# Layer-0 window mask for the running maxima: moved from identity matmuls on the tensor engine into the vector engine's max reduction

A Trainium2 kernel in raw Bass, reviewed for correctness before it was run.

## The reference

~~~python
import numpy as np
import jax
import jax.numpy as jnp
def _softmax(x, axis=-1):
    return jax.nn.softmax(x, axis=axis)
def _gelu(x):
    return jax.nn.gelu(x, approximate=True)
def _silu(x):
    return jax.nn.silu(x)
def _sigmoid(x):
    return jax.nn.sigmoid(x)
def _layernorm(x, axis=-1, eps=1e-05):
    m = jnp.mean(x, axis=axis, keepdims=True)
    v = jnp.var(x, axis=axis, keepdims=True)
    return (x - m) / jnp.sqrt(v + eps)
def _scatter_add(tgt, idx, src, axis=0):
    return tgt.at[idx].add(src)
def _segment_sum(src, seg, n):
    return jax.ops.segment_sum(src, seg, n)
kernel_name = 'mk_prb_d2_jaxref_r8_19a2d9'
def setup_inputs(seed: int=0):
    np.random.seed(seed)
    _w = jnp.asarray
    def _L0_attn_setup():
        import jax, jax.numpy as jnp
        import numpy as np
        N_HEAD = 16
        WINDOW = 128
        CAUSAL = False
        def _window_attention(x, w_in, b_in, w_out, b_out):
            B, T, D = x.shape
            H = N_HEAD
            hd = D // H
            scale = 1.0 / jnp.sqrt(jnp.float32(hd))
            qkv = jnp.einsum('btd,ed->bte', x, w_in) + b_in
            q, k, v = jnp.split(qkv, 3, axis=-1)
            q = q.reshape(B, T, H, hd).transpose(0, 2, 1, 3)
            k = k.reshape(B, T, H, hd).transpose(0, 2, 1, 3)
            v = v.reshape(B, T, H, hd).transpose(0, 2, 1, 3)
            scores = jnp.einsum('bhqd,bhkd->bhqk', q, k) * scale
            idx = jnp.arange(T)
            diff = idx[:, None] - idx[None, :]
            if CAUSAL:
                allowed = (diff >= 0) & (diff <= WINDOW)
            else:
                allowed = jnp.abs(diff) <= WINDOW
            NEG = jnp.float32(-1e+30)
            scores = jnp.where(allowed[None, None, :, :], scores, NEG)
            attn = jax.nn.softmax(scores, axis=-1)
            ctx = jnp.einsum('bhqk,bhkd->bhqd', attn, v)
            ctx = ctx.transpose(0, 2, 1, 3).reshape(B, T, D)
            out = jnp.einsum('btd,ed->bte', ctx, w_out) + b_out
            return x + out
        key = jax.random.key(seed)
        ks = jax.random.split(key, 5)
        B, T, D = (1, 512, 128)
        x = jax.random.normal(ks[0], (B, T, D), dtype=jnp.float32)
        w_in = jax.random.normal(ks[1], (3 * D, D), dtype=jnp.float32) * 0.02
        b_in = jax.random.normal(ks[2], (3 * D,), dtype=jnp.float32) * 0.02
        w_out = jax.random.normal(ks[3], (D, D), dtype=jnp.float32) * 0.02
        b_out = jax.random.normal(ks[4], (D,), dtype=jnp.float32) * 0.02
        return {'x': x, 'w_in': w_in, 'b_in': b_in, 'w_out': w_out, 'b_out': b_out}
    _L0_attn_in = _L0_attn_setup()
    def _L0_ffn_setup():
        import jax, jax.numpy as jnp
        import numpy as np
        B, S, IN, OUT = (4, 1024, 128, 128)
        EPS = 1e-06
        def _xla_quantized_matmul(x2d, weight_q, weight_scale):
            amax = jnp.max(jnp.abs(x2d), axis=-1, keepdims=True)
            x_scale = jnp.maximum(amax, EPS) / 127.0
            x_q = jnp.clip(jnp.round(x2d / x_scale), -128, 127).astype(jnp.int8)
            acc = jax.lax.dot_general(x_q, weight_q, (((1,), (1,)), ((), ())), preferred_element_type=jnp.int32)
            return acc.astype(jnp.float32) * x_scale * weight_scale[None, :]
        key = jax.random.key(seed)
        k1, k2, k3, k4 = jax.random.split(key, 4)
        x = jax.random.normal(k1, (B, S, IN), dtype=jnp.float32)
        weight_q = jax.random.randint(k2, (OUT, IN), -128, 128, dtype=jnp.int32).astype(jnp.int8)
        weight_scale = jax.random.uniform(k3, (OUT,), dtype=jnp.float32, minval=0.001, maxval=0.01)
        bias = jax.random.normal(k4, (OUT,), dtype=jnp.float32) * 0.01
        return {'x': x, 'weight_q': weight_q, 'weight_scale': weight_scale, 'bias': bias}
    _L0_ffn_in = _L0_ffn_setup()
    def _L1_attn_setup():
        import jax, jax.numpy as jnp
        import numpy as np
        D_MODEL = 128
        key = jax.random.key(seed)
        ks = jax.random.split(key, 7)
        B, S, D = (8, 256, D_MODEL)
        sc = 1.0 / np.sqrt(D)
        return {'inputs': jax.random.normal(ks[0], (B, S, D), dtype=jnp.float32), 'Wk': jax.random.normal(ks[1], (D, D), dtype=jnp.float32) * sc, 'bk': jax.random.normal(ks[2], (D,), dtype=jnp.float32) * 0.01, 'Wq': jax.random.normal(ks[3], (D, D), dtype=jnp.float32) * sc, 'bq': jax.random.normal(ks[4], (D,), dtype=jnp.float32) * 0.01, 'Wv': jax.random.normal(ks[5], (D, D), dtype=jnp.float32) * sc, 'bv': jax.random.normal(ks[6], (D,), dtype=jnp.float32) * 0.01}
    _L1_attn_in = _L1_attn_setup()
    def _L1_ffn_setup():
        import jax, jax.numpy as jnp
        import numpy as np
        DIM = 128
        HIDDEN = 256
        N_EXPERTS = 8
        TOP_K = 2
        EPS = 1e-06
        def rms_norm(x, scale, eps=EPS):
            ms = jnp.mean(jnp.square(x.astype(jnp.float32)), axis=-1, keepdims=True)
            s = scale.astype(jnp.float32) * jax.lax.rsqrt(ms + eps)
            return x * s.astype(x.dtype)
        def moe_linear(xf, ids, W):
            E = W.shape[0]
            out = jnp.zeros((xf.shape[0], W.shape[1]), dtype=xf.dtype)
            for e in range(E):
                out = out + jnp.where((ids == e)[:, None], xf @ W[e].T, 0.0)
            return out
        key = jax.random.key(seed)
        k1, k2, k3, k4 = jax.random.split(key, 4)
        x = jax.random.normal(k1, (4, 512, DIM), dtype=jnp.float32)
        norm_scale = jnp.ones((DIM,), dtype=jnp.float32)
        w_router = jax.random.normal(k2, (N_EXPERTS, DIM), dtype=jnp.float32) / np.sqrt(DIM)
        lim_up = np.sqrt(6.0 / (DIM + 2 * HIDDEN))
        w_up = jax.random.uniform(k3, (N_EXPERTS, 2 * HIDDEN, DIM), dtype=jnp.float32, minval=-lim_up, maxval=lim_up)
        lim_dn = np.sqrt(6.0 / (HIDDEN + DIM))
        w_down = jax.random.uniform(k4, (N_EXPERTS, DIM, HIDDEN), dtype=jnp.float32, minval=-lim_dn, maxval=lim_dn)
        return {'x': x, 'norm_scale': norm_scale, 'w_router': w_router, 'w_up': w_up, 'w_down': w_down}
    _L1_ffn_in = _L1_ffn_setup()
    _d = {'L0_attn_x': _L0_attn_in['x'], 'L0_attn_w_in': _L0_attn_in['w_in'], 'L0_attn_b_in': _L0_attn_in['b_in'], 'L0_attn_w_out': _L0_attn_in['w_out'], 'L0_attn_b_out': _L0_attn_in['b_out'], 'L0_ffn_weight_q': _L0_ffn_in['weight_q'], 'L0_ffn_weight_scale': _L0_ffn_in['weight_scale'], 'L0_ffn_bias': _L0_ffn_in['bias'], 'L1_attn_Wk': _L1_attn_in['Wk'], 'L1_attn_bk': _L1_attn_in['bk'], 'L1_attn_Wq': _L1_attn_in['Wq'], 'L1_attn_bq': _L1_attn_in['bq'], 'L1_attn_Wv': _L1_attn_in['Wv'], 'L1_attn_bv': _L1_attn_in['bv'], 'L1_ffn_norm_scale': _L1_ffn_in['norm_scale'], 'L1_ffn_w_router': _L1_ffn_in['w_router'], 'L1_ffn_w_up': _L1_ffn_in['w_up'], 'L1_ffn_w_down': _L1_ffn_in['w_down']}
    _x0 = _d['L0_attn_x']
    _d['L0_attn_x'] = jax.random.normal(jax.random.fold_in(jax.random.key(seed), 1), (8, 512, 128), dtype=_x0.dtype)
    del _x0
    return _d
def reference(L0_attn_x, L0_attn_w_in, L0_attn_b_in, L0_attn_w_out, L0_attn_b_out, L0_ffn_weight_q, L0_ffn_weight_scale, L0_ffn_bias, L1_attn_Wk, L1_attn_bk, L1_attn_Wq, L1_attn_bq, L1_attn_Wv, L1_attn_bv, L1_ffn_norm_scale, L1_ffn_w_router, L1_ffn_w_up, L1_ffn_w_down):
    def _L0_attn_ref(x, w_in, b_in, w_out, b_out):
        import jax, jax.numpy as jnp
        import numpy as np
        N_HEAD = 16
        WINDOW = 128
        CAUSAL = False
        def _window_attention(x, w_in, b_in, w_out, b_out):
            B, T, D = x.shape
            H = N_HEAD
            hd = D // H
            scale = 1.0 / jnp.sqrt(jnp.float32(hd))
            qkv = jnp.einsum('btd,ed->bte', x, w_in) + b_in
            q, k, v = jnp.split(qkv, 3, axis=-1)
            q = q.reshape(B, T, H, hd).transpose(0, 2, 1, 3)
            k = k.reshape(B, T, H, hd).transpose(0, 2, 1, 3)
            v = v.reshape(B, T, H, hd).transpose(0, 2, 1, 3)
            scores = jnp.einsum('bhqd,bhkd->bhqk', q, k) * scale
            idx = jnp.arange(T)
            diff = idx[:, None] - idx[None, :]
            if CAUSAL:
                allowed = (diff >= 0) & (diff <= WINDOW)
            else:
                allowed = jnp.abs(diff) <= WINDOW
            NEG = jnp.float32(-1e+30)
            scores = jnp.where(allowed[None, None, :, :], scores, NEG)
            attn = jax.nn.softmax(scores, axis=-1)
            ctx = jnp.einsum('bhqk,bhkd->bhqd', attn, v)
            ctx = ctx.transpose(0, 2, 1, 3).reshape(B, T, D)
            out = jnp.einsum('btd,ed->bte', ctx, w_out) + b_out
            return x + out
        return _window_attention(x, w_in, b_in, w_out, b_out)
    def _L0_ffn_ref(x, weight_q, weight_scale, bias):
        import jax, jax.numpy as jnp
        import numpy as np
        B, S, IN, OUT = (4, 1024, 128, 128)
        EPS = 1e-06
        def _xla_quantized_matmul(x2d, weight_q, weight_scale):
            amax = jnp.max(jnp.abs(x2d), axis=-1, keepdims=True)
            x_scale = jnp.maximum(amax, EPS) / 127.0
            x_q = jnp.clip(jnp.round(x2d / x_scale), -128, 127).astype(jnp.int8)
            acc = jax.lax.dot_general(x_q, weight_q, (((1,), (1,)), ((), ())), preferred_element_type=jnp.int32)
            return acc.astype(jnp.float32) * x_scale * weight_scale[None, :]
        orig_shape = x.shape
        x2d = x.reshape(-1, orig_shape[-1])
        out = _xla_quantized_matmul(x2d, weight_q, weight_scale)
        out = out.reshape(*orig_shape[:-1], out.shape[-1])
        out = out + bias
        return out
    def _L1_attn_ref(inputs, Wk, bk, Wq, bq, Wv, bv):
        import jax, jax.numpy as jnp
        import numpy as np
        D_MODEL = 128
        d = inputs.shape[-1]
        n = jnp.sqrt(jnp.asarray(d, dtype=jnp.float32))
        k = jnp.einsum('bsd,ed->bse', inputs, Wk) + bk
        q = jnp.einsum('bsd,ed->bse', inputs, Wq) + bq
        v = jnp.einsum('bsd,ed->bse', inputs, Wv) + bv
        scores = jnp.einsum('bqd,bkd->bqk', q, k) / n
        attn = jax.nn.softmax(scores, axis=1)
        out = jnp.einsum('bqk,bkd->bqd', attn, v) / n
        return out
    def _L1_ffn_ref(x, norm_scale, w_router, w_up, w_down):
        import jax, jax.numpy as jnp
        import numpy as np
        DIM = 128
        HIDDEN = 256
        N_EXPERTS = 8
        TOP_K = 2
        EPS = 1e-06
        def rms_norm(x, scale, eps=EPS):
            ms = jnp.mean(jnp.square(x.astype(jnp.float32)), axis=-1, keepdims=True)
            s = scale.astype(jnp.float32) * jax.lax.rsqrt(ms + eps)
            return x * s.astype(x.dtype)
        def moe_linear(xf, ids, W):
            E = W.shape[0]
            out = jnp.zeros((xf.shape[0], W.shape[1]), dtype=xf.dtype)
            for e in range(E):
                out = out + jnp.where((ids == e)[:, None], xf @ W[e].T, 0.0)
            return out
        B, S, D = x.shape
        skip = x
        xn = rms_norm(x, norm_scale)
        scores = (xn @ w_router.T).astype(jnp.float32)
        scores_topk, idx = jax.lax.top_k(scores, TOP_K)
        weights = jax.nn.softmax(scores_topk, axis=-1)
        xf = jnp.broadcast_to(xn[..., None, :], (B, S, TOP_K, D)).reshape(-1, D)
        ids = idx.reshape(-1)
        up = moe_linear(xf, ids, w_up)
        u, gate = jnp.split(up, 2, axis=-1)
        h = u * jax.nn.silu(gate)
        down = moe_linear(h, ids, w_down)
        down = down.reshape(B, S, TOP_K, D)
        out = jnp.sum(down * weights[..., None].astype(down.dtype), axis=-2)
        return out + skip
    x = L0_attn_x
    xn = _layernorm(x, axis=-1)
    x = x + _L0_attn_ref(xn, L0_attn_w_in, L0_attn_b_in, L0_attn_w_out, L0_attn_b_out) + _L0_ffn_ref(xn, L0_ffn_weight_q, L0_ffn_weight_scale, L0_ffn_bias)
    xn = _layernorm(x, axis=-1)
    x = x + _L1_attn_ref(xn, L1_attn_Wk, L1_attn_bk, L1_attn_Wq, L1_attn_bq, L1_attn_Wv, L1_attn_bv) + _L1_ffn_ref(xn, L1_ffn_norm_scale, L1_ffn_w_router, L1_ffn_w_up, L1_ffn_w_down)
    return x
_drawn_inputs = setup_inputs
def setup_inputs(seed=0):
    import zlib
    import numpy as np
    out = dict(_drawn_inputs(seed))
    spreads = {'L1_ffn_norm_scale': (1.0, 0.6)}
    factors = {'L0_attn_w_in': 8.0,
     'L0_attn_b_in': 8.0,
     'L0_attn_w_out': 8.0,
     'L0_attn_b_out': 8.0,
     'L0_ffn_bias': 25.61,
     'L1_attn_Wk': 8.0,
     'L1_attn_bk': 61.911,
     'L1_attn_Wq': 8.0,
     'L1_attn_bq': 200.0,
     'L1_attn_Wv': 8.0,
     'L1_attn_bv': 200.0}
    for name, (base, spread) in spreads.items():
        noise = np.random.default_rng([zlib.crc32(name.encode()), seed]).standard_normal(out[name].shape)
        drawn = base * np.exp(spread * noise) if base else spread * noise
        out[name] = jnp.asarray(drawn.astype(out[name].dtype))
    for name, factor in factors.items():
        out[name] = (out[name] * factor).astype(out[name].dtype)
    return out
~~~

## The kernel before

This version passed the check below.

Parts that the change does not touch are left out, as marked.

~~~python
from contextlib import ExitStack
import concourse.bass as bass
from concourse import mybir
F32 = mybir.dt.float32
BF16 = mybir.dt.bfloat16
I32 = mybir.dt.int32
U32 = mybir.dt.uint32
ALU = mybir.AluOpType
ACT = mybir.ActivationFunctionType
AX = mybir.AxisListType
P = 128
NB = 8
T = 512
NT = T // P
H = 16
HD = P // H
HG = 4
STEPS = H // HG
UNITS = 2 * NT
SLOTS = STEPS * UNITS
MAGIC = 12582912.0
NEG = -1e30
ONE_PAIR = 1.0 + 16256 / 2 ** 23
QTERMS = (0, 0, 0, 1, 1, 2)
KTERMS = (0, 1, 2, 0, 1, 0)
NTERM = len(QTERMS)
MROW = NTERM * HD
QRUNS = ((0, 3, 0), (3, 2, 1), (5, 1, 2))
KRUNS = ((0, 3), (3, 2), (5, 1))
NLOAD = 2 * (len(QRUNS) + len(KRUNS) + 1)
def window(t):
    lo, hi = max(0, t - 1), min(NT, t + 2)
    return lo * P, (hi - lo) * P
def piece_of(k):
    short, j = k % 2 == 0, k // 2
    return ((0, NT - 1) if short else (1, NT - 2))[j // HG], j % HG
def bank_of(step, n, banks):
    return banks[n % 2 if len(banks) == 2 else (2 * UNITS * step + n) % len(banks)]
def ahead(u, first):
    if first and u < UNITS // 2:
# ... lines 41 to 43 left out
    return h % 2 * (H // 2) + h // 2
def layer0(nc, ctx, x, w_inT, b_in, w_outT, b_out, wqT, wscale, fbias, x1_dram, buf, later):
    parts_dram = nc.dram_tensor("parts_dram", [NB + 1, 2, 3, P, T], BF16).ap()
    base_dram = nc.dram_tensor("base_dram", [NB + 1, P, NT, P], F32).ap()
    def sb(name, shape, dt=F32):
        return ctx.enter_context(nc.sbuf_tensor(name, shape, dt))
    def sem(name):
        return ctx.enter_context(nc.semaphore(name))
    w_in = sb("w_in", [P, 3 * P])
    w_out = sb("w_out", [P, P])
    wq8 = sb("wq8", [P, P // 4], mybir.dt.int32)
    wq = sb("wq", [P, P], BF16)
    b_col = sb("b_col", [P, 2])
    bq_col = sb("bq_col", [P, 1])
    bv_row = sb("bv_row", [P, P])
    ws_row = sb("ws_row", [P, P])
    bo_row = sb("bo_row", [P, P])
    fb_row = sb("fb_row", [P, P])
    bsum_row = sb("bsum_row", [P, P])
    ident = buf["ident"]
    ident16 = sb("ident16", [P, P], BF16)
    mask = sb("mask", [P, 2, P], BF16)
    mask_lo, mask_hi = mask[:, 0, :], mask[:, 1, :]
    mhalf = sb("mhalf", [P, NT])
    xb = sb("xb", [P, NT, P])
    stats = sb("stats", [P, NT, 6])
    mv = sb("mv", [P, NT, 2])
    veps = sb("veps", [P, NT])
    rstd = sb("rstd", [P, NT])
    xn = sb("xn", [P, NT, P])
    amax = sb("amax", [P, NT])
    xscale = sb("xscale", [P, NT])
    xrec = sb("xrec", [P, NT])
    t1 = sb("t1", [P, NT, P])
    t2 = sb("t2", [P, NT, P])
    xq = sb("xq", [P, NT, P], BF16)
    xqT = sb("xqT", [P, T], BF16)
    base0 = sb("base0", [P, NT, P])
    base1 = sb("base1", [P, NT, P])
    ffn = sb("ffn", [P, NT, P])
    base2 = sb("base2", [P, NT, P])
    base_r = sb("base_r", [P, NT, P])
    xnT = [sb(f"xnT{i}", [P, T]) for i in range(2)]
    qf, kf, rq, rk = (sb(n, [P, T]) for n in ("qf", "kf", "rq", "rk"))
# ... lines 88 to 91 left out
    Va = [sb(f"Va{i}", [P, NT, H, 32]) for i in range(2)]
    mneg = sb("mneg", [P, 2, NT * HG])
    mp = sb("mp", [P, 2, NT, 8], BF16)
    mT = sb("mT", [8, 2, T], BF16)
    Pb = sb("Pb", [P, NT, HG, 3 * P])
    cs = sb("cs", [P, HG, T])
    rec = sb("rec", [P, NT, H])
    ctxn = sb("ctxn", [P, NT, P])
    ctxT = sb("ctxT", [P, T])
    x1s, dma_x1 = buf["x1s"], buf["x1_stored"]
    A = [ctx.enter_context(nc.psum_tensor(f"A{i}", [P, 512], F32)) for i in range(2)]
    SB = [ctx.enter_context(nc.psum_tensor(f"SB{i}", [P, 2, 512], F32)) for i in range(2)]
    PV = ctx.enter_context(nc.psum_tensor("PV", [P, 512], F32))
    misc = ctx.enter_context(nc.psum_tensor("misc", [P, 512], F32))
# ... lines 106 to 108 left out
    names = """dma_w dma_x dma_base_r dma_base_w dma_pq dma_pk dma_stack dma_m dma_later pool_later
    pool_const pool_fill dve_fill pool_rs pool_ve pool_t1 pool_t2 pool_xq pool_b0 pool_b1 pool_b2 pool_rq pool_q3 pool_rk pool_k3
    pool_mask dve_const dve_bn dve_ag dve_xn dve_amax dve_xs dve_xr dve_ffn dve_max dve_mp dve_v dve_rec dve_ctx dve_x1
    act_bq act_xnT act_xqT act_qf act_q1 act_q2 act_kf act_k1 act_k2 act_exp act_pv act_mT act_ctxT
    pe_xnT pe_q pe_k pe_xqT pe_ffn pe_v pe_A pe_B pe_PV pe_mT pe_ctx pe_ctxT pe_out""".split()
    s = {n: sem(n) for n in names}
    (dma_w, dma_x, dma_base_r, dma_base_w, dma_pq, dma_pk, dma_stack, dma_m, dma_later, pool_later,
     pool_const, pool_fill, dve_fill, pool_rs, pool_ve, pool_t1, pool_t2, pool_xq, pool_b0, pool_b1, pool_b2,
     pool_rq, pool_q3, pool_rk, pool_k3,
     pool_mask, dve_const, dve_bn, dve_ag, dve_xn, dve_amax, dve_xs, dve_xr, dve_ffn, dve_max, dve_mp, dve_v,
     dve_rec, dve_ctx, dve_x1,
     act_bq, act_xnT, act_xqT, act_qf, act_q1, act_q2, act_kf, act_k1, act_k2, act_exp, act_pv, act_mT, act_ctxT,
     pe_xnT, pe_q, pe_k, pe_xqT, pe_ffn, pe_v, pe_A, pe_B, pe_PV, pe_mT, pe_ctx, pe_ctxT, pe_out) = (
        s[n] for n in names)
    NCONST = 8
    MASKS = (1, 3, 5, 6)
    NMASK = MASKS[-1]
    def batches(eng, body):
        body(0, 0, True, False)
        with eng.Fori(0, (NB - 2) // 2) as i:
            body(2 * i + 1, 1, False, False)
            body(2 * i + 2, 0, False, False)
        body(NB - 1, 1, False, True)
    block = ctx.enter_context(nc.Block())
    @block.sync
    def _(sp):
# ... lines 135 to 146 left out
        def load_q(g, pg):
            wait(dma_pq, 16 * (g + 1))
            for par in range(2):
                for n, count, part in QRUNS:
                    r0 = 64 * par + HD * n
                    src = parts_dram[g, 0, part].rearrange("(b d a) t -> b d (a t)", b=2, d=HD)[par]
                    sp.dma_start(Qs[pg][r0:r0 + count * HD, :, :].rearrange("r a t -> r (a t)"),
                                 src.unsqueeze(0).to_broadcast([count, HD, H // 2 * T])).then_inc(dma_stack, 16)
                r0 = 64 * par + MROW
                sp.dma_start(Qs[pg][r0:r0 + 2, :, :], Qs[pg][r0 + 2:r0 + 4, :, :]).then_inc(dma_stack, 16)
        def load_k(g, pg):
            wait(dma_pk, 16 * (g + 1))
            for par in range(2):
                for n, count in KRUNS:
                    r0 = 64 * par + HD * n
                    src = parts_dram[g, 1].rearrange("s (b d a) t -> b s d (a t)", b=2, d=HD)[par, 0:count]
                    heads = Ks[pg][r0:r0 + count * HD, par * H // 2:(par + 1) * H // 2, :]
                    sp.dma_start(heads.rearrange("r a t -> r (a t)"), src).then_inc(dma_stack, 16)
        def place_max(step, hg, pg):
            wait(act_mT, step + 1)
            if not (isinstance(step, int) and step == 0):
                wait(dma_m, 32 * step)
            for par in range(2):
                r0 = 64 * par + MROW
                sp.dma_start(Qs[pg][r0:r0 + 2, 2 * hg:2 * hg + 2, :],
                             mT[4 * par:4 * par + 4, hg % 2, :]).then_inc(dma_m, 16)
        sp.dma_start(xb[:], xv[0]).then_inc(dma_x, 16)
        sp.dma_start(w_in[:], w_inT).then_inc(dma_w, 16)
        sp.dma_start(w_out[:], w_outT).then_inc(dma_w, 16)
        sp.dma_start(wq8[:], wqT).then_inc(dma_w, 16)
        sp.dma_start(b_col[:], b_in[0:2 * P].rearrange("(c p) -> p c", p=P),
                     allow_slow_non_contiguous=True).then_inc(dma_w, 16)
        for row, src in ((bv_row, b_in[2 * P:3 * P]), (ws_row, wscale), (bo_row, b_out), (fb_row, fbias)):
            sp.dma_start(row[:], src.partition_broadcast(P)).then_inc(dma_w, 16)
# ... lines 181 to 224 left out
        batches(sp, body)
        wait(dma_x1, 16 * 2)
        for i in range(2):
            sp.dma_start(buf["xb"][i][:], x1v[i]).then_inc(dma_later, 16)
        for dst, src in later:
            sp.dma_start(dst[:], src).then_inc(dma_later, 16)
        wait(dve_x1, NB - 1)
        sp.dma_start(base_r[:], base_dram[NB - 1]).then_inc(dma_base_r, 16)
        wait(dve_x1, NB)
        sp.dma_start(x1v[NB - 1], x1s[:]).then_inc(dma_x1, 16)
        wait(dma_base_w, 16 * (NB + 1))
        wait(dma_stack, 16 * NLOAD * NB)
        wait(dma_later, 16 * (2 + len(later)))
    @block.gpsimd
    def _(pool):
        def wait(sem, value):
            pool.wait_ge(sem, value)
            if not isinstance(value, int):
                pool.sem_inc(pool_passed)
        pool.memset(ident[:], 0.0).then_inc(pool_const, 1)
        pool.memset(ident16[:], 0.0).then_inc(pool_const, 1)
        pool.memset(mask_lo, 0.0).then_inc(pool_const, 1)
        pool.memset(mask_hi, 0.0).then_inc(pool_const, 1)
        pool.memset(mhalf[:], -0.5).then_inc(pool_const, 1)
        wait(pool_const, 5)
        for m in (ident, ident16):
            pool.affine_select(out=m[:], in_=m[:], compare_op=ALU.not_equal, fill=1.0, base=0,
                               pattern=[[-1, P]], channel_multiplier=1).then_inc(pool_const, 1)
        pool.affine_select(out=mask_lo, in_=mask_lo, compare_op=ALU.is_ge, fill=NEG, base=0,
                           pattern=[[1, P]], channel_multiplier=-1).then_inc(pool_const, 1)
        pool.affine_select(out=mask_hi, in_=mask_hi, compare_op=ALU.is_ge, fill=NEG, base=0,
                           pattern=[[-1, P]], channel_multiplier=1).then_inc(pool_const, 1)
        def fill_q(i):
            pool.memset(Qs[i][:].bitcast(F32), 0.0).then_inc(pool_fill, 1)
        def fill_k(i):
            pool.memset(Ks[i][:].bitcast(F32), ONE_PAIR).then_inc(pool_fill, 1)
        fill_q(0)
        def rstd_of(g):
            wait(dve_ag, NT * (g + 1))
            pool.tensor_scalar(veps[:], mv[:, :, 1], 1e-5, None, ALU.add).then_inc(pool_ve, 1)
            wait(pool_ve, g + 1)
            pool.tensor_tensor(rstd[:], veps[:], mhalf[:], ALU.pow).then_inc(pool_rs, 1)
        def base_x(g):
            wait(dve_xn, NT * (g + 1))
            if not (isinstance(g, int) and g == 0):
                wait(pool_b1, g)
# ... lines 271 to 276 left out
        def quant_clip(g):
            wait(pool_t1, NT * (g + 1))
            pool.tensor_scalar(t2[:], t1[:], MAGIC - 128, MAGIC + 127, ALU.max, ALU.min).then_inc(pool_t2, 1)
        def quant_int(g):
            wait(pool_t2, g + 1)
# ... lines 282 to 300 left out
        def third(g, which):
# ... lines 302 to 305 left out
            pool.tensor_tensor(tile[:, 2, :], r[:], tile[:, 1, :], ALU.subtract).then_inc(done, 1)
        def masks(b, hg, kt):
            wait(act_exp, SLOTS * b + UNITS * hg + 2 * kt + 2)
            if kt > 0:
                blk = Pb[:, kt, :, 0:P]
                pool.affine_select(out=blk, in_=blk, compare_op=ALU.is_ge, fill=0.0, base=0,
                                   pattern=[[0, HG], [1, P]], channel_multiplier=-1).then_inc(pool_mask, 1)
            if kt < NT - 1:
                w = window(kt)[1]
                blk = Pb[:, kt, :, w - P:w]
                pool.affine_select(out=blk, in_=blk, compare_op=ALU.is_ge, fill=0.0, base=0,
                                   pattern=[[0, HG], [-1, P]], channel_multiplier=1).then_inc(pool_mask, 1)
        rstd_of(0)
        base_x(0)
# ... lines 320 to 377 left out
    def _(act):
        act.wait_ge(dma_w, 16 * NCONST)
        SC = float(HD) ** -0.5
# ... lines 381 to 440 left out
        def body(b, p, first, last):
            for u in range(SLOTS):
                exp(b, u)
                if u % UNITS == 4 and not (first and u == 4):
                    evac_pv(STEPS * b + u // UNITS - 1, (u // UNITS - 1) % STEPS)
                if (u % UNITS == 2 if u >= UNITS or not first else u == 3) and not (last and u // UNITS == STEPS - 1):
                    evac_mT(STEPS * b + u // UNITS + 1, (u // UNITS + 1) % STEPS)
                if u == 12 and not first:
# ... lines 449 to 466 left out
    def _(dve):
# ... lines 468 to 486 left out
        def absmax(g):
            dve.wait_ge(dve_xn, NT * (g + 1))
            nc.vector.tensor_reduce(amax[:], xn[:], AX.X, ALU.max, apply_absolute_value=True).then_inc(dve_amax, 1)
        def scales(g):
            dve.wait_ge(dve_amax, g + 1)
            if not (isinstance(g, int) and g == 0):
                dve.wait_ge(dve_ffn, NT * g)
            nc.vector.tensor_scalar(xscale[:], amax[:], 1e-6, 1.0 / 127.0, ALU.max, ALU.mult).then_inc(dve_xs, 1)
            dve.wait_ge(dve_xs, g + 1)
            nc.vector.reciprocal(xrec[:], xscale[:]).then_inc(dve_xr, 1)
        def ffn_out(g, tiles):
            if 0 in tiles:
                dve.wait_ge(pe_ffn, g + 1)
                if not (isinstance(g, int) and g == 0):
                    dve.wait_ge(pool_b2, g)
            for i in tiles:
                nc.vector.scalar_tensor_tensor(ffn[:, i, :], misc[:, i * P:(i + 1) * P], xscale[:, i:i + 1],
                                               ws_row[:], ALU.mult, ALU.mult).then_inc(dve_ffn, 1)
        def evac_v(g, pg):
            dve.wait_ge(pe_v, g + 1)
            if isinstance(g, int) and g == 0:
                dve.wait_ge(dve_const, 6)
            elif not (isinstance(g, int) and g == 1):
                dve.wait_ge(pe_PV, STEPS * NT * (g - 1))
            nc.vector.tensor_tensor(Va[pg][:, :, :, 0:HD], misc[:].rearrange("p (i h d) -> p i h d", i=NT, d=HD),
                                    bv_row[:].rearrange("p (h d) -> p h d", d=HD).unsqueeze(1)
                                    .to_broadcast([P, NT, H, HD]), ALU.add).then_inc(dve_v, 1)
        def maxima(step, u, par, banks=A):
            for n in (2 * u, 2 * u + 1):
                qb, h = piece_of(n)
                dve.wait_ge(pe_A, 16 * step + n + 1)
                nc.vector.tensor_reduce(mneg[:, par, qb * HG + h:qb * HG + h + 1],
                                        bank_of(step, n, banks)[:, 0:window(qb)[1]], AX.X, ALU.max,
                                        negate=True).then_inc(dve_max, 1)
        def max_parts(step, par):
            dve.wait_ge(dve_max, 16 * (step + 1))
            if not (isinstance(step, int) and step < 2):
                dve.wait_ge(pe_mT, step - 1)
            src = mneg[:, par, :].rearrange("p (q a b) -> p q b a", a=2, b=2)
            dst = mp[:, par, :, :].rearrange("p q (b s a) -> p q b s a", b=2, s=2)
            nc.vector.tensor_copy(dst[:, :, :, 0, :], src).then_inc(dve_mp, 1)
            dve.wait_ge(dve_mp, 2 * step + 1)
            nc.vector.tensor_tensor(dst[:, :, :, 1, :], src, dst[:, :, :, 0, :], ALU.subtract).then_inc(dve_mp, 1)
        def context(g, qb, bank):
            v = bank[:].rearrange("p (h w) -> p h w", w=32)
            dve.wait_ge(pe_ctx, NT * g + qb + 1)
            nc.vector.reciprocal(rec[:, qb, :], v[:, :, HD:HD + 1].rearrange("p h w -> p (h w)")).then_inc(dve_rec, 1)
            dve.wait_ge(dve_rec, NT * g + qb + 1)
            nc.vector.tensor_tensor(ctxn[:, qb, :].rearrange("p (h d) -> p h d", d=HD), v[:, :, 0:HD],
                                    rec[:, qb, :].unsqueeze(2).to_broadcast([P, H, HD]), ALU.mult).then_inc(dve_ctx, 1)
        def out_x1(g):
            dve.wait_ge(pe_out, g + 1)
            dve.wait_ge(dma_base_r, 16 * (g + 1))
            nc.vector.tensor_tensor(x1s[:].rearrange("p i d -> p (i d)"), misc[:],
                                    base_r[:].rearrange("p i d -> p (i d)"), ALU.add).then_inc(dve_x1, 1)
        def clear_k(i):
            for par in range(2):
                heads = slice(H // 2, H) if par == 0 else slice(0, H // 2)
                nc.vector.memset(Ks[i][64 * par:64 * par + 64, heads, :].bitcast(F32), 0.0).then_inc(dve_fill, 1)
        bn(0, range(NT))
        ag(0)
        norm(0, range(NT))
        absmax(0)
        scales(0)
        dve.wait_ge(dma_w, 16 * NCONST)
        nc.vector.tensor_copy(wq[:], wq8[:].bitcast(mybir.dt.int8)).then_inc(dve_const, 1)
        nc.vector.tensor_tensor(bsum_row[:], bo_row[:], fb_row[:], ALU.add).then_inc(dve_const, 1)
        dve.wait_ge(pool_fill, 2)
        clear_k(0)
        bn(1, range(NT))
        ag(1)
        norm(1, range(NT))
        for va in Va:
            nc.vector.memset(va[:], 0.0).then_inc(dve_const, 1)
        dve.wait_ge(dve_const, 4)
        for va in Va:
            nc.vector.memset(va[:, :, :, HD:HD + 1], 1.0).then_inc(dve_const, 1)
        dve.wait_ge(pool_fill, 3)
        clear_k(1)
        ffn_out(0, range(NT))
        evac_v(0, 0)
        absmax(1)
        scales(1)
        for u in range(UNITS):
            maxima(0, u, 0, early)
        max_parts(0, 0)
        for u in range(UNITS // 2):
            maxima(1, u, 1, early)
        ffn_out(1, range(NT))
        def body(b, p, first, last):
            for u in range(SLOTS):
                hg = u // UNITS
                step = STEPS * b + hg
                if u == 2 and first:
                    max_parts(1, 1)
                for n, v in ahead(u, first):
                    if not (last and hg + n >= STEPS):
                        maxima(step + n, v, (hg + n) % 2)
                if u % UNITS == 1 and not (first and hg == 0) and not (last and hg == STEPS - 1):
                    max_parts(step + 1, (hg + 1) % 2)
                if u == 3 and not last:
                    evac_v(b + 1, 1 - p)
                if u in (5, 7, 9, 11) and not first:
                    context(b - 1, (u - 5) // 2, misc)
                if u == 15 and not first:
# ... lines 592 to 607 left out
        batches(dve, body)
        for qb in range(NT):
            context(NB - 1, qb, (misc, A[0], A[1], PV)[qb])
        out_x1(NB - 1)
    @block.tensor
    def _(pe):
# ... lines 614 to 619 left out
        def project(g, pg, which, done, before):
            pe.wait_ge(act_xnT, g + 1)
            pe.wait_ge(*before)
            nc.tensor.matmul(misc[:], w_in[:, which * P:(which + 1) * P], xnT[pg][:], start=True, stop=True)\
                .then_inc(done, 1)
        def values(g, pg, before):
            pe.wait_ge(act_xnT, g + 1)
            pe.wait_ge(*before)
            for i in range(NT):
                mm = nc.tensor.matmul(misc[:, i * P:(i + 1) * P], xnT[pg][:, i * P:(i + 1) * P],
                                      w_in[:, 2 * P:3 * P], start=True, stop=True)
            mm.then_inc(pe_v, 1)
        def turn_xq(g, before):
            pe.wait_ge(pool_xq, g + 1)
            pe.wait_ge(*before)
            for i in range(NT):
                mm = nc.tensor.transpose(misc16[:, i * P:(i + 1) * P], xq[:, i, :], ident16[:])
            mm.then_inc(pe_xqT, 1)
        def ffn_mm(g, before):
            pe.wait_ge(act_xqT, g + 1)
            pe.wait_ge(*before)
            for i in range(NT):
                mm = nc.tensor.matmul(misc[:, i * P:(i + 1) * P], xqT[:, i * P:(i + 1) * P], wq[:],
                                      start=True, stop=True)
            mm.then_inc(pe_ffn, 1)
        def piece(step, n, hgs, pg, banks=A):
            qb, h = piece_of(n)
            h += HG * hgs
            lo, w = window(qb)
            idx = 16 * step + n
            if not (isinstance(step, int) and idx < len(banks)):
                pe.wait_ge(dve_max, idx - len(banks) + 1)
            out = bank_of(step, n, banks)
            nc.tensor.matmul(out[:, 0:w], Qs[pg][:, h // 2, qb * P:(qb + 1) * P], Ks[pg][:, k_slot(h), lo:lo + w],
                             start=True, stop=True)
            if 0 < qb < NT - 1:
                ends, masks = out[:, 0:4 * P].rearrange("p (n w) -> p n w", w=2 * P)[:, :, 0:P], mask[:]
            else:
                ends, masks = (out[:, w - P:w], mask_hi) if qb == 0 else (out[:, 0:P], mask_lo)
            mm = nc.tensor.matmul(ends, ident16[:], masks, start=False, stop=True, skip_group_check=True)
            mm.then_inc(pe_A, 1)
        def turn_max(step, par, before):
            pe.wait_ge(dve_mp, 2 * (step + 1))
            pe.wait_ge(*before)
            for qb in range(NT):
                mm = nc.tensor.transpose(misc16[0:8, qb * P:(qb + 1) * P], mp[:, par, qb, :], ident16[:])
            mm.then_inc(pe_mT, 1)
        def scores(b, u, p):
            hg, kt, half = u // UNITS, (u % UNITS) // 2, u % 2
            lo, w = window(kt)
            if u % UNITS == 0:
                pe.wait_ge(dma_m, 32 * (STEPS * b + hg + 1))
            if not (isinstance(b, int) and b == 0 and u < 2):
                pe.wait_ge(act_exp, SLOTS * b + u - 1)
            else:
                pe.wait_ge(dve_max, 3 * UNITS - 2 + 2 * u)
            for j in range(2):
                h = HG * hg + 2 * half + j
                mm = nc.tensor.matmul(SB[u % 2][:, j, 0:w], Ks[p][:, k_slot(h), kt * P:(kt + 1) * P],
                                      Qs[p][:, h // 2, lo:lo + w], start=True, stop=True)
            mm.then_inc(pe_B, 1)
        def attend(step, hg, kt, p):
            pe.wait_ge(pool_mask, NMASK * step + MASKS[kt])
            if kt == 0 and not (isinstance(step, int) and step == 0):
                pe.wait_ge(act_pv, step)
            lo, w = window(kt)
            for c in range(HG):
                mm = nc.tensor.matmul(PV[32 * c:32 * c + 32, lo:lo + w], Va[p][:, kt, HG * hg + c, :],
                                      Pb[:, kt, c, 0:w], start=kt == 0, stop=True, skip_group_check=True,
                                      tile_position=(0, 32 * c))
            mm.then_inc(pe_PV, 1)
        def turn_ctx(g, qb, bank, before):
            pe.wait_ge(act_pv, STEPS * (g + 1))
            pe.wait_ge(*before)
            for hg in range(STEPS):
                mm = nc.tensor.transpose(bank[:, hg * P:(hg + 1) * P], cs[:, hg, qb * P:(qb + 1) * P], ident[:])
            mm.then_inc(pe_ctx, 1)
        def turn_ctxn(g, before):
            pe.wait_ge(dve_ctx, NT * (g + 1))
            pe.wait_ge(*before)
            for qb in range(NT):
                mm = nc.tensor.transpose(misc[:, qb * P:(qb + 1) * P], ctxn[:, qb, :], ident[:])
            mm.then_inc(pe_ctxT, 1)
        def out_mm(g):
            pe.wait_ge(act_ctxT, g + 1)
            for i in range(NT):
                mm = nc.tensor.matmul(misc[:, i * P:(i + 1) * P], ctxT[:, i * P:(i + 1) * P], w_out[:],
                                      start=True, stop=True)
            mm.then_inc(pe_out, 1)
        pe.wait_ge(pool_const, 9)
        pe.wait_ge(dma_w, 16 * NCONST)
        pe.wait_ge(dve_const, 1)
        turn_xn(0, (dve_xn, NT))
        project(0, 0, 0, pe_q, (act_xnT, 1))
        project(0, 0, 1, pe_k, (act_q1, 1))
        turn_xn(1, (act_k1, 1))
        project(1, 1, 0, pe_q, (act_xnT, 2))
        project(1, 1, 1, pe_k, (act_q1, 2))
        turn_xq(0, (act_k1, 2))
        pe.wait_ge(dve_const, 1)
        ffn_mm(0, (act_xqT, 1))
        values(0, 0, (dve_ffn, NT))
        pe.wait_ge(dma_stack, 16 * NLOAD)
        for n in range(2 * UNITS):
            piece(0, n, 0, 0, early)
        turn_max(0, 0, (dve_v, 1))
        for n in range(UNITS):
            piece(1, n, 1, 0, early)
            if n == 3:
                turn_xq(1, (act_mT, 1))
        ffn_mm(1, (act_xqT, 2))
        def body(b, p, first, last):
            o = 1 - p
            for u in range(SLOTS):
# ... lines 734 to 738 left out
                for k, unit in ahead(u, first):
                    if not (last and hg + k >= STEPS):
                        for n in (2 * unit, 2 * unit + 1):
                            piece(step + k, n, (hg + k) % STEPS, p if hg + k < STEPS else o)
                if u == 2 and not first:
                    turn_max(step + 1, 1, (dve_ffn, NT * ((b + 2) if not last else NB)))
                elif u == 3 and first:
                    turn_max(step + 1, 1, (dve_ffn, 2 * NT))
                elif u == 10:
                    turn_max(step + 1, 0, (dve_ctx, NT * (b - 1) + 3) if not first else (act_mT, step + 1))
                elif u == 18:
                    turn_max(step + 1, 1, (act_xnT, b + 3) if not last else (dve_x1, b))
                elif u == 26 and not last:
                    turn_max(step + 1, 0, (act_xqT, b + 3))
                if u == 3 and not last:
                    values(b + 1, o, (act_mT, STEPS * b + 2))
                if not first:
                    if u in (5, 7, 9, 11):
                        turn_ctx(b - 1, (u - 5) // 2, misc, {5: (dve_v, b + 2) if not last else (act_mT, STEPS * b + 2),
                                                       11: (act_mT, STEPS * b + 3)}
                                 .get(u, (dve_ctx, NT * (b - 1) + (u - 5) // 2)))
# ... lines 760 to 763 left out
                if not last:
                    if u == 16:
                        turn_xn(b + 2, (dve_x1, b) if not first else (act_mT, STEPS * b + 3))
                    if u == 20:
                        project(b + 2, p, 0, pe_q, (act_mT, STEPS * b + 4))
# ... lines 769 to 774 left out
                if v in (1, 3) and not (first and hg == 0):
                    attend(step - 1, (hg - 1) % STEPS, NT - 2 + v // 2, p if hg else o)
                elif v in (5, 7):
                    attend(step, hg, (v - 5) // 2, p)
        batches(pe, body)
        attend(STEPS * NB - 1, STEPS - 1, NT - 2, 1)
        attend(STEPS * NB - 1, STEPS - 1, NT - 1, 1)
        for qb in range(NT):
            turn_ctx(NB - 1, qb, (misc, A[0], A[1], PV)[qb], (act_mT, STEPS * NB))
        turn_ctxn(NB - 1, (act_mT, STEPS * NB))
        out_mm(NB - 1)
NE = 8
HID = 256
TOPK = 2
TOKENS = NB * T
ROW = P + 2
CAP = TOKENS + P
NTILES = -(-(TOKENS * TOPK + NE * (P - 1)) // P // 8) * 8
def layer1_inputs(nc, ctx):
    def sb(name, shape, dt=F32):
        return ctx.enter_context(nc.sbuf_tensor("l1_" + name, shape, dt))
# ... lines 796 to 804 left out
    buf["x1_stored"] = ctx.enter_context(nc.semaphore("x1_stored"))
    return buf
def layer1(nc, ctx, x1, buf, xs, x2b, tab, w_up, w_dn, w_up_in, w_dn_in):
    def sb(name, shape, dt=F32):
        return ctx.enter_context(nc.sbuf_tensor(name, shape, dt))
    def sem(name):
        return ctx.enter_context(nc.semaphore(name))
# ... lines 812 to 855 left out
    M = [sb(f"M{i}", [P, NT, NE], BF16) for i in range(2)]
    S = [sb(f"S{i}", [P, NE], BF16) for i in range(2)]
# ... lines 858 to 878 left out
    Sb = [ctx.enter_context(nc.psum_tensor(f"l1_S{i}", [P, 512], F32)) for i in range(NT)]
    XV = ctx.enter_context(nc.psum_tensor("l1_XV", [P, 512], F32))
    QK = ctx.enter_context(nc.psum_tensor("l1_QK", [P, 512], F32))
    RT = ctx.enter_context(nc.psum_tensor("l1_RT", [P, 512], F32))
    OU = ctx.enter_context(nc.psum_tensor("l1_OU", [P, 512], F32))
# ... lines 884 to 897 left out
    NCP = 5
    RA = 13
    RB = 11
    ISC = float(P) ** -0.5
# ... lines 902 to 935 left out
    def _(pool):
# ... lines 937 to 966 left out
        root_0()
        pool.memset(mhalves[:], -0.5).then_inc(pool_const, 1)
        pool.iota(iota8i[:], [[1, NE]], base=0, channel_multiplier=0).then_inc(pool_const, 1)
        pool.iota(dest_i[:], [[TOPK * P, NT], [1, TOPK]], base=0, channel_multiplier=TOPK).then_inc(pool_const, 1)
        pool.iota(tile_i[:], [[1, NTILES]], base=0, channel_multiplier=0).then_inc(pool_const, 1)
        pool.iota(nine_i[:], [[1, NE + 1]], base=0, channel_multiplier=0).then_inc(pool_const, 1)
        wait(pool_const, NCP)
        roots(0, 0)
        base_of(0, 0)
# ... lines 976 to 984 left out
    def _(act):
# ... lines 986 to 1023 left out
        def body(g, p, last, prior):
            if not last:
                evac_xnT(g + 1)
            for kt in range(NT):
                act.wait_ge(dve_max, NT * g + kt + 1)
                act.wait_ge(pe_out, g)
                act.wait_ge(dve_rec, NT * g)
# ... lines 1031 to 1042 left out
    def _(dve):
# ... lines 1044 to 1066 left out
        def route_a(g, pg):
            done = [RA * g]
            def step(ins, wait=True):
                ins.then_inc(dve_ra, 1)
                done[0] = done[0] + 1
# ... lines 1072 to 1096 left out
        def route_b(g, p):
            done = [RB * g]
            def step(ins, wait=True):
                ins.then_inc(dve_rb, 1)
                done[0] = done[0] + 1
# ... lines 1102 to 1126 left out
        stat(1, 1)
        dve.wait_ge(pool_const, NCP)
        nc.vector.tensor_copy(iota8[:], iota8i[:]).then_inc(dve_const, 1)
        nc.vector.tensor_scalar(ebase[:], iota8i[:], float(CAP), None, ALU.mult).then_inc(dve_const, 1)
# ... lines 1131 to 1141 left out
        fin = [0]
        def step(ins, wait=True):
            ins.then_inc(dve_fin, 1)
            fin[0] += 1
# ... lines 1146 to 1152 left out
        def body(g, p, last, prior):
# ... lines 1154 to 1157 left out
            for kt in range(NT):
                dve.wait_ge(pe_S, NT * g + kt + 1)
                dve.wait_ge(act_exp, NT * g)
                nc.vector.tensor_reduce(mneg[:, kt:kt + 1], Sb[kt][:], AX.X, ALU.max, negate=True)\
                    .then_inc(dve_max, 1)
            if not last:
                ranks(g, last)
# ... lines 1165 to 1201 left out
    def _(pe):
# ... lines 1203 to 1208 left out
        def rank(g, p, last):
# ... lines 1210 to 1219 left out
            if last:
                out = RT[:, 128:128 + NE]
                for j in range(NT):
                    nc.tensor.matmul(out, ones[:], M[p][:, j, :], start=j == 0, stop=False)
                nc.tensor.matmul(out, ones[:], S[p][:], start=False, stop=True).then_inc(pe_cnt, 1)
        def q(g):
            pe.wait_ge(act_xnT, g + 1)
            pe.wait_ge(act_k, g)
            nc.tensor.matmul(QK[:], wq[:], xnT[:], start=True, stop=True).then_inc(pe_q, 1)
        def k(g):
            pe.wait_ge(act_q, g + 1)
            nc.tensor.matmul(QK[:], wk[:], xnT[:], start=True, stop=True).then_inc(pe_k, 1)
        def values(g):
            for i in range(NT):
# ... lines 1234 to 1275 left out
def experts(nc, ctx, xs, yk, w_up, w_dn, tab, ident):
    def sb(name, shape, dt=F32):
        return ctx.enter_context(nc.sbuf_tensor(name, shape, dt))
    def sem(name):
        return ctx.enter_context(nc.semaphore(name))
    R = 8
# ... lines 1282 to 1287 left out
    XT = [ctx.enter_context(nc.psum_tensor(f"XT{i}", [P, 512], F32)) for i in range(2)]
    UP = [ctx.enter_context(nc.psum_tensor(f"UP{i}", [P, 512], F32)) for i in range(2)]
    HT = [ctx.enter_context(nc.psum_tensor(f"HT{i}", [P, 512], F32)) for i in range(2)]
    DN = [ctx.enter_context(nc.psum_tensor(f"DN{i}", [P, 512], F32)) for i in range(2)]
# ... lines 1292 to 1380 left out
    def _(pe):
# ... lines 1382 to 1407 left out
        def body(t0, i):
            experts_of = {n: expert_kept(n) for n in kept if lag(t0, n, 0)}
            for r in range(R):
# ... lines 1411 to 1414 left out
                nc.tensor.matmul(UP[r % 2][:], xT[r % 2][:],
                                 w_up[:, bass.ds(experts_of[r], 1), :].rearrange("p a d -> p (a d)"),
                                 start=True, stop=True).then_inc(pe_up, 1)
                if r < R - 1:
                    experts_of[r + 1] = expert_of(t + 1)
# ... lines 1420 to 1433 left out
def combine(nc, ctx, yk, x2b, out):
    yb = ctx.enter_context(nc.sbuf_tensor("yb", [P, NB, NT, TOPK, P], F32))
    ysum = ctx.enter_context(nc.sbuf_tensor("ysum", [P, NB, NT, P], F32))
    res = ctx.enter_context(nc.sbuf_tensor("res", [P, NB, NT, P], F32))
    loaded = [ctx.enter_context(nc.semaphore(f"cb_load{b}")) for b in range(NB)]
    added, done, stored = (ctx.enter_context(nc.semaphore("cb_" + n)) for n in ("added", "done", "stored"))
# ... lines 1440 to 1459 left out
def build(nc, x, w_inT, b_in, w_outT, b_out, wqT, wscale, fbias, WqT, bq, WkT, bk, WvT, bv, nscale, wrT,
          w_up_in, w_dn_in, out):
    x1 = nc.dram_tensor("x1_dram", [NB, T, P], F32).ap()
    xs = nc.dram_tensor("expert_rows", [NE * CAP + P, ROW], F32).ap()
    yk = nc.dram_tensor("results", [TOKENS * TOPK, P], F32).ap()
    with ExitStack() as outer:
        def sb(name, shape, dt=F32):
            return outer.enter_context(nc.sbuf_tensor(name, shape, dt))
# ... lines 1468 to 1488 left out
def kernel(**inputs):
# ... lines 1490 to 1505 left out
    args = [nc.dram_tensor(k, v.shape, mybir.dt.from_np(v.dtype), kind="ExternalInput").ap()
            for k, v in arrays.items()]
    args.append(nc.dram_tensor("out", [NB, T, P], F32, kind="ExternalOutput").ap())
# ... lines 1509 to 1512 left out
~~~

## The change

The row maxima of the windowed attention scores need the out-of-window corners suppressed. The old version added a bf16 mask into PSUM with a second, identity matmul per piece. The new version keeps one fp32 mask row laid out as low triangle, zeros and high triangle. It lets one vector instruction add the mask, negate and take the minimum, so the tensor engine issues one matmul per piece and the negated maximum still lands in `mneg`.

~~~diff
--- before.py
+++ after.py
@@ -61,10 +61,11 @@
     fb_row = sb("fb_row", [P, P])
     bsum_row = sb("bsum_row", [P, P])
     ident = buf["ident"]
     ident16 = sb("ident16", [P, P], BF16)
-    mask = sb("mask", [P, 2, P], BF16)
-    mask_lo, mask_hi = mask[:, 0, :], mask[:, 1, :]
+    mask = sb("mask", [P, 3 * P])
+    mask_lo, mask_hi = mask[:, 0:P], mask[:, 2 * P:3 * P]
+    masked = sb("masked", [P, 3 * P], BF16)
     mhalf = sb("mhalf", [P, NT])
     xb = sb("xb", [P, NT, P])
     stats = sb("stats", [P, NT, 6])
     mv = sb("mv", [P, NT, 2])
@@ -242,12 +243,11 @@
             if not isinstance(value, int):
                 pool.sem_inc(pool_passed)
         pool.memset(ident[:], 0.0).then_inc(pool_const, 1)
         pool.memset(ident16[:], 0.0).then_inc(pool_const, 1)
-        pool.memset(mask_lo, 0.0).then_inc(pool_const, 1)
-        pool.memset(mask_hi, 0.0).then_inc(pool_const, 1)
+        pool.memset(mask[:], 0.0).then_inc(pool_const, 1)
         pool.memset(mhalf[:], -0.5).then_inc(pool_const, 1)
-        wait(pool_const, 5)
+        wait(pool_const, 4)
         for m in (ident, ident16):
             pool.affine_select(out=m[:], in_=m[:], compare_op=ALU.not_equal, fill=1.0, base=0,
                                pattern=[[-1, P]], channel_multiplier=1).then_inc(pool_const, 1)
         pool.affine_select(out=mask_lo, in_=mask_lo, compare_op=ALU.is_ge, fill=NEG, base=0,
@@ -514,11 +514,12 @@
         def maxima(step, u, par, banks=A):
             for n in (2 * u, 2 * u + 1):
                 qb, h = piece_of(n)
                 dve.wait_ge(pe_A, 16 * step + n + 1)
-                nc.vector.tensor_reduce(mneg[:, par, qb * HG + h:qb * HG + h + 1],
-                                        bank_of(step, n, banks)[:, 0:window(qb)[1]], AX.X, ALU.max,
-                                        negate=True).then_inc(dve_max, 1)
+                w, skip = window(qb)[1], P if qb == 0 else 0
+                nc.vector.tensor_tensor_reduce(masked[:, 0:w], bank_of(step, n, banks)[:, 0:w],
+                                               mask[:, skip:skip + w], -1.0, 3e38, ALU.add, ALU.min,
+                                               mneg[:, par, qb * HG + h:qb * HG + h + 1]).then_inc(dve_max, 1)
         def max_parts(step, par):
             dve.wait_ge(dve_max, 16 * (step + 1))
             if not (isinstance(step, int) and step < 2):
                 dve.wait_ge(pe_mT, step - 1)
@@ -566,8 +567,9 @@
         ffn_out(0, range(NT))
         evac_v(0, 0)
         absmax(1)
         scales(1)
+        dve.wait_ge(pool_const, 8)
         for u in range(UNITS):
             maxima(0, u, 0, early)
         max_parts(0, 0)
         for u in range(UNITS // 2):
@@ -650,15 +652,9 @@
             if not (isinstance(step, int) and idx < len(banks)):
                 pe.wait_ge(dve_max, idx - len(banks) + 1)
             out = bank_of(step, n, banks)
             nc.tensor.matmul(out[:, 0:w], Qs[pg][:, h // 2, qb * P:(qb + 1) * P], Ks[pg][:, k_slot(h), lo:lo + w],
-                             start=True, stop=True)
-            if 0 < qb < NT - 1:
-                ends, masks = out[:, 0:4 * P].rearrange("p (n w) -> p n w", w=2 * P)[:, :, 0:P], mask[:]
-            else:
-                ends, masks = (out[:, w - P:w], mask_hi) if qb == 0 else (out[:, 0:P], mask_lo)
-            mm = nc.tensor.matmul(ends, ident16[:], masks, start=False, stop=True, skip_group_check=True)
-            mm.then_inc(pe_A, 1)
+                             start=True, stop=True).then_inc(pe_A, 1)
         def turn_max(step, par, before):
             pe.wait_ge(dve_mp, 2 * (step + 1))
             pe.wait_ge(*before)
             for qb in range(NT):
@@ -705,9 +701,9 @@
             for i in range(NT):
                 mm = nc.tensor.matmul(misc[:, i * P:(i + 1) * P], ctxT[:, i * P:(i + 1) * P], w_out[:],
                                       start=True, stop=True)
             mm.then_inc(pe_out, 1)
-        pe.wait_ge(pool_const, 9)
+        pe.wait_ge(pool_const, 8)
         pe.wait_ge(dma_w, 16 * NCONST)
         pe.wait_ge(dve_const, 1)
         turn_xn(0, (dve_xn, NT))
         project(0, 0, 0, pe_q, (act_xnT, 1))
~~~

## The check

The check is the build for the chip, then a run in the instruction-level simulator with its race detector on. The run must end, and the outputs must be finite and agree with the reference within bounds. The ways it can end:

A. it passes
B. a data race: two accesses to the same memory (SBUF, PSUM or DRAM) that nothing orders, a PSUM bank conflict among them
C. a semaphore race: a wait that different increments can meet, or an increment or clear that is not ordered with a wait and can change what the wait sees
D. deadlock or hang: instructions wait on each other for ever, whether the build finds the cycle, the simulator stops, or the run times out
E. NaN or inf turns up in an output or on the way
F. wrong values: finite, but they differ from the reference by more than the check allows
G. a read of memory that was never written or still holds another tile's data, or an access out of bounds
H. the build refuses the kernel: no space, an operand or instruction that the hardware rules do not allow, or a check of the builder such as low-precision accumulation
I. the chip stops the program with an error

## The review, before the run

**Mask contents and slices.** `mask` is `[P, 3 * P]`: low triangle, zeros, high triangle. Query block 0 has keys 0..255, so `skip = P` selects zeros then high. Block 3 has `w = 256` and `skip = 0`, which selects low then zeros. Blocks 1 and 2 take all 384 columns. The triangles are right: the low block allows `j >= p` and the high block `j <= p`, both meaning distance at most 128.

**Arithmetic.** This reads the operands as scale -1.0, start value 3e38, then the two ops and the accumulator output. The result is min of -(s + mask), which equals -max(s + mask). The scratch holds at most about 1e30, finite in bf16. `mneg` stays fp32. Even a rounded maximum would only shift a softmax row uniformly, because the denominator comes from the ones column of `Va`. Low risk.

**`pool_const`.** Four memsets, then `wait(pool_const, 4)`, then four selects, for a total of 8. The tensor engine waits for 8 and the vector engine gains `dve.wait_ge(pool_const, 8)` before its first use of `mask`. No visible layer-0 wait for 9 remains.

**`pe_A` and `dve_max`.** Each piece still raises `pe_A` once, now on the score matmul itself. Each reduction still raises `dve_max` once. `max_parts` waits for `16 * (step + 1)`, and `scores` uses counts that have not changed.

**PSUM.** The reuse wait `pe.wait_ge(dve_max, idx - len(banks) + 1)` still covers the reader of each bank. All `w` columns read are written by a `start=True` matmul. The vector instruction has one PSUM and one SBUF tensor input, so the PSUM page's limit of one PSUM tensor input holds. Both start at partition 0.

**Space.** `mask` grows from 512 to 1536 bytes per partition and `masked` adds 768, a net 1792. The layer-0 tensors come to roughly 150 KiB, so this probably fits beside the weights.

**`masked`, the place that deserves least trust.** It is a single scratch tile, and every call in `maxima` writes it from column 0 (`masked[:, 0:w]`). Nobody reads it, but consecutive calls overwrite the same bytes. The only wait between them inside `maxima` is `dve.wait_ge(pe_A, 16 * step + n + 1)`.

With the two `A` banks, piece `n` on the tensor engine waited for `dve_max >= idx - 1`. That proves reductions up to `idx - 2` are complete. Reduction `idx` is therefore ordered after `idx - 2`, but that wait does not order it after `idx - 1`.

In the prologue the gap can be wider. The first `len(early)` pieces of step 0 skip the `dve_max` wait altogether, so reductions 0 and 1 have no semaphore path between them. Both have `qb` 0 and write columns 0..255.

Only vector queue order separates these writes. The vector-engine page says the drain between two vector instructions is not a data-visibility fence. Its measured failures are reads after writes, so silicon may well be harmless here. The question is whether the detector accepts program order for two writes.

The kernel's own habits point to no. The `Va` setup puts `dve.wait_ge(dve_const, 4)` between two memsets of the same tile on the same engine. `scales` waits on `dve_ffn` before rewriting `xscale`, which vector instructions read. The old `maxima` had no scratch, and its `mneg` columns were distinct within a step, so this exposure is new. A wait on `dve_max` for the previous reduction would close it, as would enough scratch copies for the bank depth.

**Remaining doubts.** Builder support for this reduction with `ALU.min` and a bf16 scratch output is not shown in the code. If the detector takes same-engine write order as sufficient, the version passes.

Chances: A 36%, B 47%, C 1%, D 3%, E 2%, F 3%, G 1%, H 6%, I 1%.

Forecast: B

## The result

The version failed with a data race.

~~~text
RaceCondition: Single-core race (core 0)
WRITE(masked) without proper synchronization with prior op WRITE(masked) which is DVE instruction #46, but this WRITE is only synchronized with DVE instructions through #44.
Prior Instruction I-1853 : DVE TENSOR_TENSOR_REDUCE_ADD_MIN wait:S[pe_A]>=1 out=[dt.bfloat16@masked_set:[[384, 128], [1, 256]], dt.float32@mneg_set:[[32, 128], [1, 1]]] in=[dt.float32@A0_set:[[512, 128], [1, 256]], dt.float32@mask_set+128:[[384, 128], [1, 256]], 300000000000000000000000000000000000000, -1] isa_opcode=174 verify=True op_name=TENSOR_TENSOR_REDUCE_ADD_MIN rd1_en=True subdim=0 shape=CustomDveShape.TTSS imm2=0.0 row=1 perf_max=0 stateful=False 
Current Instruction I-1855 : DVE TENSOR_TENSOR_REDUCE_ADD_MIN wait:S[pe_A]>=2 out=[dt.bfloat16@masked_set:[[384, 128], [1, 384]], dt.float32@mneg_set+4:[[32, 128], [1, 1]]] in=[dt.float32@A1_set:[[512, 128], [1, 384]], dt.float32@mask_set:[[384, 128], [1, 384]], 300000000000000000000000000000000000000, -1] isa_opcode=174 verify=True op_name=TENSOR_TENSOR_REDUCE_ADD_MIN rd1_en=True subdim=0 shape=CustomDveShape.TTSS imm2=0.0 row=1 perf_max=0 stateful=False 
~~~

## The repair

A later version passed the same check. Against the failing version:

~~~diff
--- before.py
+++ after.py
@@ -58,19 +58,18 @@
     bv_row = sb("bv_row", [P, P])
     ws_row = sb("ws_row", [P, P])
     bo_row = sb("bo_row", [P, P])
     fb_row = sb("fb_row", [P, P])
     bsum_row = sb("bsum_row", [P, P])
     ident = buf["ident"]
     ident16 = sb("ident16", [P, P], BF16)
     mask = sb("mask", [P, 3 * P])
     mask_lo, mask_hi = mask[:, 0:P], mask[:, 2 * P:3 * P]
-    masked = sb("masked", [P, 3 * P], BF16)
     mhalf = sb("mhalf", [P, NT])
     xb = sb("xb", [P, NT, P])
     stats = sb("stats", [P, NT, 6])
     mv = sb("mv", [P, NT, 2])
     veps = sb("veps", [P, NT])
     rstd = sb("rstd", [P, NT])
     xn = sb("xn", [P, NT, P])
     amax = sb("amax", [P, NT])
     xscale = sb("xscale", [P, NT])
@@ -509,21 +508,23 @@
             elif not (isinstance(g, int) and g == 1):
                 dve.wait_ge(pe_PV, STEPS * NT * (g - 1))
             nc.vector.tensor_tensor(Va[pg][:, :, :, 0:HD], misc[:].rearrange("p (i h d) -> p i h d", i=NT, d=HD),
                                     bv_row[:].rearrange("p (h d) -> p h d", d=HD).unsqueeze(1)
                                     .to_broadcast([P, NT, H, HD]), ALU.add).then_inc(dve_v, 1)
         def maxima(step, u, par, banks=A):
             for n in (2 * u, 2 * u + 1):
                 qb, h = piece_of(n)
                 dve.wait_ge(pe_A, 16 * step + n + 1)
+                if not isinstance(step, int):
+                    dve.sem_inc(dve_passed)
                 w, skip = window(qb)[1], P if qb == 0 else 0
-                nc.vector.tensor_tensor_reduce(masked[:, 0:w], bank_of(step, n, banks)[:, 0:w],
-                                               mask[:, skip:skip + w], -1.0, 3e38, ALU.add, ALU.min,
+                scores_of = bank_of(step, n, banks)[:, 0:w]
+                nc.vector.tensor_tensor_reduce(scores_of, scores_of, mask[:, skip:skip + w], -1.0, 3e38, ALU.add, ALU.min,
                                                mneg[:, par, qb * HG + h:qb * HG + h + 1]).then_inc(dve_max, 1)
         def max_parts(step, par):
             dve.wait_ge(dve_max, 16 * (step + 1))
             if not (isinstance(step, int) and step < 2):
                 dve.wait_ge(pe_mT, step - 1)
             src = mneg[:, par, :].rearrange("p (q a b) -> p q b a", a=2, b=2)
             dst = mp[:, par, :, :].rearrange("p q (b s a) -> p q b s a", b=2, s=2)
             nc.vector.tensor_copy(dst[:, :, :, 0, :], src).then_inc(dve_mp, 1)
             dve.wait_ge(dve_mp, 2 * step + 1)
~~~

## Which parts matter

Each of these was run through the same check:

- only the part of the repair at lines 518 to 520 (from `w, skip = window(qb)[1], P if qb == 0 else 0`) of the failing version: passed the check

## Why

**The fault.** The change gives the vector reduction a full-width output that nobody needs: `nc.vector.tensor_tensor_reduce(masked[:, 0:w], ...`. `masked` is one tile, `masked = sb("masked", [P, 3 * P], BF16)`, and every call writes it from column 0. The old `tensor_reduce` wrote only its own `mneg` column, so the shared scratch is new.

**The first two trips.** `maxima` waits with `dve.wait_ge(pe_A, 16 * step + n + 1)`. At step 0, `n = 0` gives `pe_A >= 1` and `n = 1` gives `pe_A >= 2`, the two waits in the message. `piece_of(0)` is query block 0, so `w` is 256. `piece_of(1)` is query block 1, so `w` is 384. The message shows these widths, banks `A0` and `A1`, and `mneg` offsets 0 and 4. The two writes share columns 0..255 of `masked`.

**Why nothing orders them.** On the tensor engine, `piece` skips its `dve_max` wait while `idx < len(banks)`, so neither of the first two score matmuls waits for a reduction. `pe_A` reaching 2 says nothing about the first reduction. The first reduction raises `dve_max`, but no wait on it stands before the second. The detector therefore finds the second write synchronized only through vector instruction #44, while the first write is #46. It does not count vector program order as synchronization. Counted back from #46 in the printed order, #45 is the `reciprocal` and #44 the `tensor_scalar` of `scales(1)`, so `dve.wait_ge(dve_xs, g + 1)` between them is the likely wait behind #44.

**The same gap later.** With the two `A` banks, piece `idx` waits for `dve_max >= idx - 1`, so reductions up to `idx - 2` are complete. That wait does not order reduction `idx` after `idx - 1`. The first pair is where the detector stopped.

**What removes it.** The part run alone, starting at `w, skip = window(qb)[1], P if qb == 0 else 0`, passed. It names the score slice `scores_of` and makes it both first input and output. The full-width result now lands in the PSUM bank that the piece already owns.

With the two `A` banks, consecutive reductions then write different banks. `maxima` writes a bank again only after the next `start=True` matmul into it, which itself waits `pe.wait_ge(dve_max, idx - len(banks) + 1)`. The existing handshake thus orders the next vector write to that bank after the previous one. The output is now fp32, which meets the PSUM page's 4-byte rule for vector writes. The overwritten scores serve only the maxima, since `scores` recomputes its own into `SB`.

This cures the race: the shared location is no longer written, and the bank written in its place has a real ordering chain.

**What is unrelated.** Deleting the `masked` allocation only frees space. The `dve.sem_inc(dve_passed)` lines are not needed for this check either, because the part without them passed. Their purpose is not shown.

**Not run:** keeping `masked` and waiting on `dve_max` for the previous reduction before each call. That should also order the writes, at the price of serialising the reductions on completion.

## On a chip

Wrong results from this fault are unlikely on a chip, because the two writes only disturb each other's bytes in `masked` and the code reads those bytes nowhere; the full repair deletes the tile along with its single use and still passes. This rests on the code. The stale data that the vector-engine page measures between unwaited vector instructions comes from reads after writes, and nothing shown measures two overlapping writes.

## The review in hindsight

The review forecast B and named the exact tile and pair. The deciding step was to ask what orders one call of `maxima` after the previous one: "That proves reductions up to `idx - 2` are complete." It then noted that the first pieces skip even that wait. It also took the kernel's own practice, a `dve_const` wait between two memsets of one `Va` tile, as evidence that vector program order would not be accepted. The run confirmed that.

One statement is wrong. "Both have `qb` 0 and write columns 0..255." `piece_of(1)` has `short` false and `j = 0`, so it returns query block 1, whose window is 384 columns. The tool shows `[1, 384]` and `mneg_set+4` for the second write. The overlap on columns 0..255 still exists, so the conclusion stands, but the detail should have been computed from `piece_of`.

The doubt about builder support for `ALU.min` with a bf16 scratch output was fair. The run answered it: the instruction was built, and the race is what stopped the version.

## What to carry to other kernels

When a reduction is replaced by an instruction that also writes a full-width output, treat that throwaway output as a real buffer and find a semaphore that orders each write after the previous one. The race detector here rejected two same-engine writes to one scratch tile although nothing read it. Count which earlier reductions the existing waits prove complete: a two-bank handshake proves the one before last, not the last. Writing the unwanted result in place, into a buffer already covered by a producer-consumer handshake, can close the gap without a new wait; check that nothing needs the old contents and that the buffer allows the write, since vector writes to PSUM call for a 4-byte dtype.
